# A change to a kernel

A Trainium2 kernel in raw Bass. Each change is traced through the code before it is run; then its result is given, and at the end why.

## The inputs

From the reference program:

~~~python
kernel_name = 'mk_sandwich_d2_jaxref_r8_529ce3'
~~~

The reference program's inputs, by name, type and shape:

~~~text
L0_attn_x: float32 [2, 1024, 128]
L0_attn_w_rms_mix: float32 [128]
L0_attn_w_rms_ffn: float32 [128]
L0_attn_Wg: float32 [128, 128]
L0_attn_bg: float32 [128]
L0_attn_Wv: float32 [128, 128]
L0_attn_bv: float32 [128]
L0_attn_Wd: float32 [128, 128]
L0_attn_bd: float32 [128]
L0_attn_W_gate: float32 [128, 384]
L0_attn_W_up: float32 [128, 384]
L0_attn_W_out: float32 [384, 128]
L0_ffn_Wqkv: float32 [6, 128, 3072]
L0_ffn_q_scale: float32 [6, 64]
L0_ffn_k_scale: float32 [6, 64]
L0_ffn_Wo: float32 [6, 1024, 128]
L0_ffn_ln_g: float32 [6, 128]
L0_ffn_ln_b: float32 [6, 128]
L0_ffn_W1: float32 [6, 128, 682]
L0_ffn_b1: float32 [6, 682]
L0_ffn_W2: float32 [6, 341, 128]
L0_ffn_b2: float32 [6, 128]
L1_attn_W_qkv: float32 [384, 128]
L1_attn_W_out: float32 [128, 128]
L1_ffn_gate_w: float32 [128, 8]
L1_ffn_Wg: float32 [8, 128, 256]
L1_ffn_Wu: float32 [8, 128, 256]
L1_ffn_Wd: float32 [8, 256, 128]
~~~

## The kernel

This version passes the check below. Parts that the changes do not touch are left out, as marked.

~~~python
import concourse.bass as bass
import numpy as np
from concourse import mybir
from contextlib import ExitStack
F32 = mybir.dt.float32
BF16 = mybir.dt.bfloat16
ALU = mybir.AluOpType
ACT = mybir.ActivationFunctionType
AX = mybir.AxisListType
P = 128
B, S, D = 2, 1024, 128
NT = S // P
HALF = 512
NH = S // HALF
DEPTH, HEADS, DH, WIN = 6, 16, 64, 32
PAIRS = HEADS // 2
CH = 4
CB = NT // CH
KW = WIN + P
FA = 384
FI = 341
FJ = [128, 128, FI - 256]
NE, EI, TOPK = 8, 256, 128
LH, LC = 16, 8
NEG = -2.0 ** 100
STAGES = "ABCD"
LAYERS = 6
class Flow:
    def __init__(self, ctx, nc, name):
        self.sem = ctx.enter_context(nc.semaphore(name))
        self.used = 0
    def take(self, n=1):
        self.used += n
        return self.used
    def peek(self, n):
        return self.used + n
    def settle(self, eng):
        if self.used:
            eng.sem_inc(self.sem, -self.used)
        self.used = 0
def mixed_layers_kernel(nc, a, out, stages):
    ctx = ExitStack()
    with ctx:
        def sb(name, shape, dt=F32):
            return ctx.enter_context(nc.sbuf_tensor(name, shape, dt))
        def flow(name):
            return Flow(ctx, nc, name)
        X = sb("X", [P, B * NT, D])
        XT = sb("XT", [P, B, S])
        XN = sb("XN", [P, S])
        YT = sb("YT", [P, S])
        NTOK = sb("NTOK", [P, NT, D])
        XS = sb("XS", [P, S])
        XS1 = sb("XS1", [P, S])
        ident = sb("ident", [P, P])
        identb = sb("identb", [P, P], BF16)
        bandmask = sb("bandmask", [P, 2, 2, 2 * WIN], BF16)
        minus_half = sb("minus_half", [P, 8])
        eps_tile = sb("eps_tile", [P, 4])
        NTOK1 = sb("NTOK1", [P, NT, D])
        bn, bn1 = sb("bn", [P, NT, 6]), sb("bn1", [P, NT, 6])
        mv, mv1 = sb("mv", [P, NT, 2]), sb("mv1", [P, NT, 2])
        ms, ms1 = sb("ms", [P, NT]), sb("ms1", [P, NT])
        ve, ve1 = sb("ve", [P, NT]), sb("ve1", [P, NT])
        rstd, rstd1 = sb("rstd", [P, NT]), sb("rstd1", [P, NT])
        nmr = sb("nmr", [P, NT])
        NTOKk, bnk, mvk = (NTOK, NTOK1), (bn, bn1), (mv, mv1)
        msk, vek, rstdk = (ms, ms1), (ve, ve1), (rstd, rstd1)
        WQ = sb("WQ", [P, PAIRS * 384])
        WO = sb("WO", [P, PAIRS, D])
        W1 = sb("W1", [P, 2 * FI])
        W2 = sb("W2", [P, 3, D])
        PL = sb("PL", [P, 9])
        QKS = sb("QKS", [P, 2, 256])
        COS0 = sb("COS0", [P, NT, 256])
        SIN0 = sb("SIN0", [P, NT, 256])
        COSL = sb("COSL", [P, NT, 256])
        SINL = sb("SINL", [P, NT, 256])
        COSL1 = sb("COSL1", [P, NT, 256])
        SINL1 = sb("SINL1", [P, NT, 256])
        QKT = sb("QKT", [P, 2, WIN + S])
# ... lines 82 to 88 stand in the diff
        R2 = sb("R2", [P, CB, 256])
        R2B = sb("R2B", [P, CB, 256])
        RR = sb("RR", [P, CB, 256])
        QK = sb("QK", [P, 2, CB, 2, P])
        NMX = sb("NMX", [P, 4])
        PB = sb("PB", [P, 2, 4, 2 * WIN])
        PSUMS = sb("PSUMS", [P, 2, 4])
        RO = sb("RO", [P, 2, 4])
        RKB = sb("RKB", [32 + B * NE, HALF], BF16)
        BIG = sb("BIG", [P, PAIRS * S])
        OTS = BIG[:, :].rearrange("p (h s) -> p h s", h=PAIRS)
        PS = ctx.enter_context(nc.psum_tensor("PS", [P, 8, HALF], F32))
        x_loaded, mask_loaded, stage_a_loaded, tables_loaded, wq_loaded, s_out = (
            ctx.enter_context(nc.semaphore(n)) for n in
            ("x_loaded", "mask_loaded", "stage_a_loaded", "tables_loaded", "wqkv_loaded", "out_written"))
        def bank_tiles(bank, t):
            return PS[:, bank + t // 4, (t % 4) * P:(t % 4 + 1) * P]
        made = flow("constants_made")
        W3 = BIG[:, 0:3 * D].rearrange("p (k n) -> p k n", k=3)
        WGA = BIG[:, 384:384 + FA]
        WUA = BIG[:, 768:768 + FA]
        WOA = BIG[:, 1152:1152 + FA].rearrange("p (j n) -> p j n", j=3)
        PA = BIG[:, 1536:1541]
        bandmask_f32 = BIG[:, 7168:7168 + 3 * KW].rearrange("p (m k) -> p m k", m=3)
        with nc.Block() as block:
            @block.sync
            def _(sp):
                sp.dma_start(X[:, :, :], a["x"].rearrange("(t p) d -> p t d", p=P)).then_inc(x_loaded, 16)
                sp.dma_start(bandmask_f32, a["bandmask"]).then_inc(mask_loaded, 16)
                for dst, name in ((W3, "w3"), (WGA, "wga"), (WUA, "wua"), (WOA, "woa"), (PA, "pa")):
                    sp.dma_start(dst, a[name]).then_inc(stage_a_loaded, 16)
                sp.dma_start(COS0[:, :, :], a["cos"]).then_inc(tables_loaded, 16)
                sp.dma_start(SIN0[:, :, :], a["sin"]).then_inc(tables_loaded, 16)
                scales = a["qks"][0:1, :, :].partition_broadcast(P)
                sp.dma_start(QKS[:, :, :], scales.rearrange("p o k n -> p (o k) n")).then_inc(tables_loaded, 16)
                sp.dma_start(WQ[:, :], a["wqkv"][0, :, :]).then_inc(wq_loaded, 16)
                sp.wait_ge(x_loaded, 16)
                sp.wait_ge(mask_loaded, 16)
                sp.wait_ge(stage_a_loaded, 5 * 16)
            @block.scalar
            def _(act):
                act.wait_ge(mask_loaded, 16)
                for g in range(4):
                    rows, keys = slice(WIN * g, WIN * g + WIN), slice(WIN * g, WIN * g + 2 * WIN)
                    tiles = bandmask[rows, :, :, :].rearrange("p v t k -> p (v t) k")
                    nc.scalar.activation(tiles[:, 0, :], bandmask_f32[rows, 0, keys], ACT.Copy)
                    nc.scalar.activation(tiles[:, 1:4, :], bandmask_f32[rows, 1, keys].unsqueeze(1)
                                         .to_broadcast([WIN, 3, 2 * WIN]), ACT.Copy)
            @block.gpsimd
            def _(pool):
                pool.memset(ident[:, :], 0.0).then_inc(made.sem, 1)
                pool.memset(identb[:, :], 0.0).then_inc(made.sem, 1)
                pool.memset(minus_half[:, :], -0.5)
                pool.memset(VS[0:WIN, 0, 0, :], 0.0)
                pool.memset(QKT[:, 1, 0:WIN], 0.0)
                pool.wait_ge(made.sem, made.take(2))
                for m in (ident, identb):
                    pool.affine_select(out=m[:, :], in_=m[:, :], compare_op=ALU.not_equal, fill=1.0,
                                       base=0, pattern=[[-1, P]], channel_multiplier=1)
                made.settle(pool)
        to_tokens = flow("tile_transposed_to_tokens")
        stats_in = flow("bn_stats_done")
        aggr_in = flow("mean_var_done")
        var_in = flow("variance_ready")
        rstd_in = flow("rstd_ready")
        ntok_in = flow("normalised_tile_ready")
        nfeat_in = flow("normalised_half_in_psum")
        res_in = flow("normalised_tile_for_residual")
        rstd_first = flow("rstd_of_first_part_ready")
        shift_first = flow("shift_of_first_part_ready")
        ntok_first = flow("normalised_tile_of_first_part_ready")
        class Part:
            def __init__(self, tokens=None, features=None, dst=None, scale=1.0, residual=None):
                self.tokens, self.features, self.dst = tokens, features, dst
                self.scale, self.residual = scale, residual
            def source(self, k, t):
                return self.tokens(t) if self.tokens is not None else bank_tiles(4 * k, t)
        def norm(*parts, rms=False, eps=1e-5):
            split = len(parts) > 1
            with nc.Block() as block:
# ... lines 169 to 190 left out
                def _(dve):
                    def statistics(k, part, tiles):
# ... lines 193 to 202 left out
                        if rms:
# ... lines 204 to 206 left out
                            nc.vector.scalar_tensor_tensor(ve[:, cols], ms[:, cols], eps, mv[:, cols, 1],
                                                           ALU.add, ALU.add).then_inc(var_in.sem, 1)
                        else:
                            nc.vector.tensor_scalar(ve[:, cols], mv[:, cols, 1], eps, None, ALU.add)\
# ... lines 211 to 234 left out
                    for k, part in enumerate(parts):
                        if part.residual is not None:
                            ready = ntok_first if split and k == 0 else res_in
                            dve.wait_ge(ready.sem, ready.take(NT))
                            nc.vector.tensor_tensor(part.residual, part.residual, NTOKk[k][:, :, :], ALU.add)
# ... lines 240 to 246 left out
                def _(pool):
                    for k in range(len(parts)):
                        done = rstd_first if split and k == 0 else rstd_in
                        for h in range(NH):
                            cols = slice(4 * h, 4 * h + 4)
                            pool.wait_ge(var_in.sem, var_in.take())
                            nc.gpsimd.tensor_tensor(rstdk[k][:, cols], vek[k][:, cols], minus_half[:, 0:4],
# ... lines 254 to 278 left out
        def x_tiles(b):
            return lambda t: X[:, bass.ds(b * NT + t, 1), :].rearrange("p o d -> p (o d)")
        def x_batch(b):
            return X[:, bass.ds(b * NT, NT), :]
# ... lines 283 to 285 left out
        if "A" in stages:
# ... lines 287 to 293 left out
            SGA = SQ[:, :, :, :].rearrange("p k a b -> p k (a b)")
# ... lines 295 to 304 left out
            with nc.Block() as block:
# ... lines 306 to 323 left out
                def _(dve):
                    def operands(b, h):
# ... lines 326 to 330 left out
                        nc.vector.tensor_scalar(SCA[b][:, cols], SCA[b][:, cols], 0.998, 0.001,
                                                ALU.mult, ALU.add).then_inc(scan_in.sem, 1)
                    def scan(b):
                        dve.wait_ge(scan_in.sem, scan_in.take(4))
                        nc.vector.tensor_tensor_scan(YTa[b], SCA[b], SCX[b], 0.0, ALU.mult, ALU.add)\
                            .then_inc(scan_in.sem, 1)
                    def residual(b):
                        dve.wait_ge(scan_in.sem, scan_in.take())
                        nc.vector.tensor_tensor(X1[b], YTa[b], XSa[b][:, :], ALU.add)
# ... lines 340 to 355 left out
            with nc.Block() as block:
# ... lines 357 to 391 left out
                def _(dve):
# ... lines 393 to 401 left out
                    def output(n):
                        b, cols = n // 2, slice(n % 2 * HALF, (n % 2 + 1) * HALF)
                        dve.wait_ge(ffn_in.sem, ffn_in.take())
                        nc.vector.tensor_tensor(YTa[b][:, cols], PS[:, 4 + n, :], X1[b][:, cols], ALU.add)
# ... lines 406 to 417 left out
        if "B" in stages:
# ... lines 419 to 422 left out
            SINs = [t[:, :, :].rearrange("p t (g v d) -> p t g v d", v=2, d=DH // 2) for t in SINk]
            R2s = [t[:, :, :].rearrange("p j (g v d) -> p j g v d", v=2, d=DH // 2) for t in R2k]
            RRg = RR[:, :, :].rearrange("p j (g d) -> p (j g) d", d=DH)
            QKg = [QK[:, k, :, :, :].rearrange("p j k (h d) -> p (j k h) d", d=DH) for k in range(2)]
# ... lines 427 to 429 left out
            PQ, TQ, SC, PX, PO = PS[:, 0:2, :], PS[:, 2, :], PS[:, 3:5, :], PS[:, 5, :], PS[:, 6:8, :]
# ... lines 431 to 442 left out
            sq_in = flow("squares_ready")
# ... lines 444 to 504 left out
            with nc.Block() as block:
# ... lines 506 to 564 left out
                def _(pe):
                    def project_qk(m):
# ... lines 567 to 575 left out
                        for j in range(CB):
                            t0 = (CB * c + j) * P
                            mm = nc.tensor.matmul(PQ[:, m % 2, j * 256:(j + 1) * 256],
# ... lines 579 to 646 left out
                    def step(g):
# ... lines 648 to 687 left out
                            for h in range(2):
                                nc.tensor.matmul(
                                    SC[:, h, 0:P], identb[:, :],
                                    bandmask[:, 0 if c == 0 else 1, :, :].rearrange("p t k -> p (t k)"),
                                    start=True, stop=False)
                        if there(g):
                            c = g % CH
                            pe.wait_ge(qkt_in.sem, qkt_in.take())
                            for t in range(2):
                                for w in range(4):
                                    for h in range(2):
                                        rows = slice(DH * h, DH * h + DH)
                                        t0 = window_start(c, w, t)
                                        mm = nc.tensor.matmul(
                                            SC[WIN * w:WIN * w + WIN, h, DH * t:DH * t + DH],
                                            QKT[rows, 0, WIN + t0:2 * WIN + t0],
                                            QKT[rows, 1, t0:t0 + 2 * WIN],
                                            start=False, stop=t == 1)
                            mm.then_inc(sc_in.sem, 1)
                        if there(g - 3):
                            c = (g - 3) % CH
                            if g - 3 > 0:
                                pe.wait_ge(o_free.sem, o_free.take())
                            for w in range(4):
                                for t in range(2):
                                    for h in range(2):
                                        keys = slice(2 * WIN * t, 2 * WIN * t + 2 * WIN)
                                        vals = VX if w % 2 else VS
                                        cols = 256 + P * h + WIN * w
                                        mm = nc.tensor.matmul(
                                            PO[DH * h:DH * h + DH, t, WIN * w:WIN * w + WIN],
                                            vals[keys, c, w // 2, DH * h:DH * h + DH],
                                            XB[keys, (g - 1) % CH, cols:cols + WIN],
                                            start=True, stop=True)
                            mm.then_inc(o_ps.sem, 1)
                        if ffn:
                            feed_forward(*ffn, g)
                    def settle():
                        for f in (*vs_dma, qk_in, pn_in, sc_free, qkt_in, xs_dma, wq_in, vp_in, o_free,
                                  layer_pe, shift_in, ntok_in, xn_in, gelu_free, xo_in):
                            f.settle(pe)
                    for g in range(-3, TOTAL + 4):
                        step(g)
                    pe.wait_ge(sc_free.sem, sc_free.take())
                    pe.wait_ge(o_free.sem, o_free.take())
                    pe.wait_ge(xo_in.sem, xo_in.take(NH))
                    settle()
                @block.scalar
                def _(act):
                    def feed_forward(l, b, g):
                        def shift(h):
                            act.wait_ge(x_in.sem, x_in.take())
                            first = 1 if h == 0 else 0
                            nc.scalar.activation(
                                YT[D // 2:P, h * HALF + first:(h + 1) * HALF],
                                XT[D // 2:P, b, h * HALF - 1 + first:(h + 1) * HALF - 1],
                                ACT.Copy).then_inc(shift_in.sem, 1)
                        def affine(h):
                            act.wait_ge(nfeat_in.sem, nfeat_in.take())
                            nc.scalar.activation(XN[:, h * HALF:(h + 1) * HALF], PS[:, FEAT[h], :],
                                                 ACT.Identity, scale=PL[:, 0:1], bias=PL[:, 1:2])\
                                .then_inc(xn_in.sem, 1)
                        def gelu(i):
                            w, j = FJ[i % 3], i % 3
                            act.wait_ge(gate_in.sem, gate_in.take())
                            nc.scalar.activation(GL[i % 2][0:w, :], GU[i % 2][0][0:w, :], ACT.Gelu,
                                                 bias=PL[0:w, 5 + j:6 + j]).then_inc(gelu_in.sem, 1)
                        if b == 0:
                            act.wait_ge(layer_act.sem, layer_act.take())
                        nc.scalar.activation(eps_tile[0:1, 0:1], minus_half[0:1, 0:1], ACT.Gelu)
                        shift(0)
                        affine(0)
                        shift(1)
                        if there(g + 4):
                            squares(g + 4)
                        gelu(0)
                        gelu(1)
                        affine(1)
                        for i in range(2, 6):
                            gelu(i)
# ... lines 768 to 775 stand in the diff
                        nc.scalar.activation(
                            OTS[:, pair, c * CB * P:(c + 1) * CB * P]
                            .rearrange("p (j t q) -> p t j q", j=CB, t=2),
                            PO[:, :, 0:P].rearrange("p t (j q) -> p t j q", j=CB), ACT.Copy)\
                            .then_inc(o_free.sem, 1)
                    def step(g):
                        values, probs = there(g), there(g - 2)
                        if there(g):
                            c = g % CH
                            act.wait_ge(qkt_ps.sem, qkt_ps.take())
                            nc.scalar.activation(
                                QKT[:, :, WIN + c * CB * P:WIN + (c + 1) * CB * P],
                                TQ.rearrange("p (k s) -> p k s", k=2), ACT.Copy).then_inc(qkt_in.sem, 1)
                        if there(g - 4) and not feed_forward_at(g - 1):
                            outputs(g - 4)
                        if values or probs:
                            cols = slice(0 if values else 256, 512 if probs else 256)
                            act.wait_ge(vp_ps.sem, vp_ps.take())
                            nc.scalar.activation(XB[:, g % CH, cols], PX[:, cols], ACT.Copy)\
                                .then_inc(vp_in.sem, 1)
                        if there(g + 3) and not feed_forward_at(g - 1):
                            squares(g + 3)
                        if there(g):
                            act.wait_ge(nmx_in.sem, nmx_in.take())
                            for h in range(2):
                                for t in range(2):
                                    u = 2 * h + t
                                    ex = nc.scalar.activation(PB[:, g % 2, u, :],
                                                              SC[:, h, DH * t:DH * t + DH], ACT.Exp,
                                                              bias=NMX[:, u:u + 1],
                                                              accum_out=PSUMS[:, g % 2, u:u + 1])
                            ex.then_inc(sc_free.sem, 1)
                        if feed_forward_at(g):
                            outputs(g - 3)
                            feed_forward(*feed_forward_at(g), g)
                    for g in range(-3, TOTAL + 4):
                        step(g)
                    for f in (proj_in, qkt_ps, vp_ps, o_ps, nmx_in, layer_act, x_in, nfeat_in, gate_in):
                        f.settle(act)
                @block.vector
                def _(dve):
                    def feed_forward(l, b):
                        def residual(h):
                            dve.wait_ge(wo_in.sem, wo_in.take())
                            cols = slice(h * HALF, (h + 1) * HALF)
                            nc.vector.tensor_tensor(XT[:, b, cols], XT[:, b, cols], PS[:, WOUT[h], :], ALU.add)\
                                .then_inc(x_in_dve.sem, 1)
                            dve.wait_ge(x_in_dve.sem, x_in_dve.take())
                            dve.sem_inc(x_in.sem, 1)
                            nc.vector.tensor_copy(YT[0:D // 2, cols], XT[0:D // 2, b, cols])\
                                .then_inc(shift_in.sem, 1)
                        def statistics(h):
                            dve.wait_ge(to_tokens.sem, to_tokens.take())
                            for t, tile in tokens_of(h):
                                nc.vector.bn_stats(bn[:, t, :], tile).then_inc(stats_in.sem, 1)
                            for t, tile in tokens_of(h):
                                dve.wait_ge(stats_in.sem, stats_in.take())
                                nc.vector.bn_aggr(mv[:, t, :], bn[:, t, :]).then_inc(aggr_in.sem, 1)
                            dve.wait_ge(aggr_in.sem, aggr_in.take(4))
                            nc.vector.tensor_scalar(ve[:, 4 * h:4 * h + 4], mv[:, 4 * h:4 * h + 4, 1],
                                                    1e-5, None, ALU.add).then_inc(var_in.sem, 1)
                        def normalise(h):
                            dve.wait_ge(rstd_in.sem, rstd_in.take())
                            for t, tile in tokens_of(h):
                                nc.vector.tensor_scalar(NTOK[:, t, :], tile, mv[:, t, 0:1],
                                                        rstd[:, t:t + 1], ALU.subtract, ALU.mult)\
                                    .then_inc(ntok_in.sem, 1)
                        def gated(i):
                            h, j, w = i // 3, i % 3, FJ[i % 3]
                            dve.wait_ge(gelu_in.sem, gelu_in.take())
                            dve.wait_ge(up_in.sem, up_in.take())
                            nc.vector.scalar_tensor_tensor(
                                HB[0:w, j, h * HALF:(h + 1) * HALF], GU[i % 2][1][0:w, :],
                                PL[0:w, 2 + j:3 + j], GL[i % 2][0:w, :], ALU.add, ALU.mult)\
                                .then_inc(gelu_free.sem, 1)
                        def add_out(h):
                            dve.wait_ge(wo_in.sem, wo_in.take())
                            cols = slice(h * HALF, (h + 1) * HALF)
                            nc.vector.scalar_tensor_tensor(XT[:, b, cols], PS[:, DOWN[h], :], PL[:, 8:9],
                                                           XT[:, b, cols], ALU.add, ALU.add)\
                                .then_inc(xo_in.sem, 1)
                        if b == 0:
                            dve.wait_ge(layer_dve.sem, layer_dve.take())
                        residual(0)
                        statistics(0)
                        normalise(0)
                        residual(1)
                        statistics(1)
                        gated(0)
                        normalise(1)
                        for i in range(1, 4):
                            gated(i)
                        add_out(0)
                        gated(4)
                        gated(5)
                        add_out(1)
                    def step(g):
                        if there(g + 2):
                            l, b, pair, c = where(g + 2)
                            t = slice(CB * c, CB * c + CB)
                            qk = PQ[:, g % 2, :].rearrange("p (j n) -> p j n", j=CB)
                            qk5 = qk.rearrange("p j (g v d) -> p j g v d", v=2, d=DH // 2)
                            if (g + 2) % (B * SLOT) == 0:
                                if l > 0:
                                    dve.wait_ge(table_in.sem, table_in.take(2))
                                if 0 < l < LAYERS - 1:
# ... lines 882 to 888 stand in the diff
                            dve.wait_ge(sc_free.sem, g)
                            nc.vector.reciprocal(RO[:, k, :], PSUMS[:, k, :]).then_inc(ro_in.sem, 1)
                        if there(g + 2):
                            nc.vector.tensor_tensor(
                                R2s[g % 2].rearrange("p j g v d -> p (j g) v d"),
                                qk5[:, :, :, ::-1, :].rearrange("p j g v d -> p (j g) v d"),
                                SINs[l % 2][:, t, :, :, :].rearrange("p j g v d -> p (j g) v d"), ALU.mult)\
                                .then_inc(rot_in.sem, 1)
                        if there(g - 1):
                            dve.wait_ge(ro_in.sem, ro_in.take())
                            nc.vector.tensor_tensor(
                                PB[:, k, :, :], PB[:, k, :, :],
                                RO[:, k, :].unsqueeze(2).to_broadcast([P, 4, 2 * WIN]), ALU.mult)\
                                .then_inc(pn_in.sem, 1)
                        def maxima():
                            dve.wait_ge(sc_in.sem, sc_in.take())
                            nc.vector.tensor_reduce(
                                NMX[:, :].rearrange("p (h t) -> p h t", h=2),
                                SC[:, :, 0:P].rearrange("p h (t k) -> p h t k", t=2),
                                AX.X, ALU.max, negate=True).then_inc(nmx_in.sem, 1)
                        tail = feed_forward_at(g - 1)
                        if there(g) and not tail:
                            maxima()
                        if there(g + 1):
                            dve.wait_ge(rr_in.sem, rr_in.take())
                            nc.vector.scalar_tensor_tensor(QKg[(g + 1) % 2], RN[:, (g + 1) % 2, :].unsqueeze(2)
                                                           .to_broadcast([P, 8, DH]), 1e12, RRg,
                                                           ALU.min, ALU.mult)\
                                .then_inc(qk_in.sem, 1)
                        if tail:
                            feed_forward(*tail)
                            if there(g):
                                maxima()
                    for g in range(-3, TOTAL + 4):
                        step(g)
                    for f in (rr_in, table_in, sq_in, sc_in, ro_in, layer_dve, wo_in, x_in_dve, to_tokens,
                              stats_in, aggr_in, rstd_in, gelu_in, up_in):
                        f.settle(dve)
                @block.gpsimd
                def _(pool):
                    def feed_forward(l, b):
                        def inverse_deviation(h):
                            pool.wait_ge(var_in.sem, var_in.take())
                            nc.gpsimd.tensor_tensor(rstd[:, 4 * h:4 * h + 4], ve[:, 4 * h:4 * h + 4],
                                                    minus_half[:, 0:4], ALU.pow).then_inc(rstd_in.sem, 1)
                        tables = b == 0 and l + 1 < LAYERS
                        if tables:
                            pool.wait_ge(qks_in.sem, qks_in.take())
                            make_table(nc.gpsimd, l + 1, 0)
                        for h in range(NH):
                            inverse_deviation(h)
                        if tables:
                            make_table(nc.gpsimd, l + 1, 1)
                    def step(g):
                        if there(g + 1):
                            pool.wait_ge(rot_in.sem, rot_in.take())
                            if g + 1 > 0:
                                pool.wait_ge(qk_in.sem, g + 1)
                            nc.gpsimd.tensor_tensor(RR[:, :, :], R1k[(g + 1) % 2][:, :, :], R2k[(g + 1) % 2][:, :, :],
                                                    ALU.add)\
# ... lines 949 to 955 stand in the diff
                    for g in range(-3, TOTAL + 4):
                        step(g)
                    for f in (rot_in, n2_in, var_in, qks_in):
                        f.settle(pool)
            norm(*[Part(features=XT[:, b, :], residual=x_batch(b)) for b in range(B)])
        if "C" in stages:
            WC = BIG[:, 0:384]
            WOC = BIG[:, 384:512]
            HM = BIG[:, 512:516]
            BDM = BIG[:, 640:768]
            CAU = BIG[:, 768:896]
            QM = BIG[:, 3200:3200 + S].rearrange("p (t j s) -> p t j s", j=4, s=P)
            AM = [r[:, :, :].rearrange("p a b -> p (a b)").rearrange("p (g n) -> p g n", g=4)
                  for r in (COS0, XT)]
            ONES = SIN0[:, 4:8, :].rearrange("p a b -> p (a b)")
            CMASK = SQ[:, 0, :, :].rearrange("p g d -> p (g d)").rearrange("p (j n) -> p j n", n=P)
            VM = [r[:, :, :].rearrange("p a b -> p (a b)").rearrange("p (j n) -> p j n", n=P)
                  for r in (R1, R2)]
            layer_c = flow("stage_c_weights_in")
            qv_ps = flow("qv_tile_in_psum")
            qv_in = flow("qv_tile_copied")
            qv_free = flow("qv_bank_copied")
            k_ps = flow("k_in_psum")
            kmx_in = flow("k_max_ready")
            ke_in = flow("k_exp_ready")
            ke_pe = flow("k_exp_ready_for_transposes")
            z_in = flow("k_cumulated")
            qs_in = flow("q_softmax_step")
            qe_in = flow("q_shifted")
            qx_in = flow("q_exp_ready")
            qn_in = flow("q_normalised")
            qt_ps = flow("q_transposed")
            ket_in = flow("k_token_major_ready")
            qp_in = flow("q_scaled_ready")
            kt_ps = flow("k_transposed")
            qm_in = flow("q_by_head_ready")
            qm_used = flow("q_by_head_used")
            a_ps = flow("scores_in_psum")
            a_in = flow("scores_masked")
            st_ps = flow("state_update_in_psum")
            bdt_in = flow("state_update_masked")
            bd_in = flow("state_ready")
            oc_ps = flow("linear_out_in_psum")
            vm_in = flow("values_masked")
            vm_used = flow("masked_values_used")
            oct_in = flow("linear_out_feature_major")
            yc_ps = flow("projection_in_psum")
            with nc.Block() as block:
                @block.sync
                def _(sp):
                    for dst, n in ((WC, "wc"), (WOC, "woc"), (HM, "headmask"), (BDM, "blockdiag"),
                                   (CAU, "causal"), (CMASK, "colmask")):
                        sp.dma_start(dst, a[n]).then_inc(layer_c.sem, 16)
                    sp.wait_ge(layer_c.sem, layer_c.take(96))
                    layer_c.settle(sp)
                @block.vector
                def _(dve):
                    nc.vector.memset(ONES, 1.0)
            SINGLE = "p a b -> p (a b)"
            KEk = [r[:, 0:4, :].rearrange(SINGLE) for r in (COSL, COSL1)]
            ZRk = [r[:, 4:8, :].rearrange(SINGLE) for r in (COSL, COSL1)]
            KETk = [r[:, 0:4, :].rearrange("p a (c n) -> p (a c) n", n=P) for r in (SINL, SINL1)]
            QPk = [r[:, 4:8, :].rearrange(SINGLE) for r in (SINL, SINL1)]
            QVk = [BIG[:, o:o + NT * 256].rearrange("p (t n) -> p t n", n=256) for o in (1152, 4224)]
            SQ8k = [q[:, :, 0:P].rearrange("p t (h c) -> p t h c", c=LC) for q in QVk]
            BDk = [[BIG[:, o:o + P] for o in offsets] for offsets in ((896, 7296), (7424, 7552))]
            BDTk = [BIG[:, o:o + P] for o in (1024, 7680)]
            XBC = XB[:, :, :].rearrange("p c n -> p (c n)")
            XNk, ZEk, YTk = (XN[:, :], XBC[:, 0:S]), (XS, XS1), (YT[:, :], XS[:, :])
            OCTk = [SIN0[:, 0:4, :].rearrange(SINGLE), XN[:, :]]
            qk3 = [(r[:, 0, 0:P], r[:, 0, P:2 * P], r[:, 1, 0:P]) for r in (RR, R1B)]
            norm(*[Part(tokens=x_tiles(b), dst=XNk[b]) for b in range(B)])
            with nc.Block() as block:
                @block.tensor
                def _(pe):
                    def keys(b):
                        for h in range(NH):
                            mm = nc.tensor.matmul(PS[:, h, :], WC[:, 256:384], XNk[b][:, h * HALF:(h + 1) * HALF],
                                                  start=True, stop=True)
                        mm.then_inc(k_ps.sem, 1)
# ... lines 1036 to 1100 left out
                def _(dve):
                    def max_k(b):
                        dve.wait_ge(k_ps.sem, k_ps.take())
                        nc.vector.tensor_reduce(NMX[:, b:b + 1], PS[:, 0:2, :], AX.XY, ALU.max, negate=True)\
                            .then_inc(kmx_in.sem, 1)
                    def shift_q(b):
                        qh = qk3[b][0].rearrange("p (t h) -> p t h", h=LH)
                        dve.wait_ge(qv_in.sem, qv_in.take())
                        nc.vector.tensor_reduce(qh, SQ8k[b], AX.X, ALU.max).then_inc(qs_in.sem, 1)
# ... lines 1110 to 1116 left out
                    def cumulate_k(b):
                        dve.wait_ge(ke_in.sem, ke_in.take())
                        nc.vector.tensor_tensor_scan(ZRk[b], ONES, KEk[b], 0.0, ALU.mult, ALU.add)\
                            .then_inc(z_in.sem, 1)
                    def normalise_q(b):
                        qsum, qr = qk3[b][1:]
                        dve.wait_ge(qx_in.sem, qx_in.take())
                        nc.vector.tensor_reduce(qsum.rearrange("p (t h) -> p t h", h=LH), SQ8k[b], AX.X, ALU.add)\
# ... lines 1125 to 1135 left out
                    def invert_z(b):
                        dve.wait_ge(z_in.sem, z_in.take())
                        nc.vector.tensor_scalar(ZEk[b][:, :], ZRk[b], 1e-9, None, ALU.add).then_inc(z_in.sem, 1)
# ... lines 1139 to 1163 left out
            with nc.Block() as block:
# ... lines 1165 to 1218 left out
                def _(dve):
                    for i in range(TILES):
# ... lines 1221 to 1231 left out
                        if i < TILES - B:
# ... lines 1233 to 1236 left out
                            nc.vector.tensor_tensor(BDk[b][(t + 1) % 2], BDk[b][t % 2], BDTk[b], ALU.add)\
# ... lines 1238 to 1277 left out
        if "D" in stages:
# ... lines 1279 to 1298 left out
            SGD, GSD, HD, HTD = SQ[:, 0, 0:4, :].rearrange("p a b -> p (a b)"), R1[:, 0, :], \
# ... lines 1300 to 1347 left out
            with nc.Block() as block:
# ... lines 1349 to 1364 left out
                def _(dve):
# ... lines 1366 to 1368 left out
                    for b in range(B):
                        dve.wait_ge(lg_ps.sem, lg_ps.take())
                        nc.vector.tensor_reduce(msk[b][:, :], pl[b], AX.X, ALU.max).then_inc(lg_in.sem, 1)
# ... lines 1372 to 1375 left out
                    for b in range(B):
                        dve.wait_ge(lx_in.sem, lx_in.take())
                        nc.vector.tensor_reduce(vek[b][:, :], LEk[b], AX.X, ALU.add).then_inc(lg_in.sem, 1)
# ... lines 1379 to 1387 left out
            with nc.Block() as block:
# ... lines 1389 to 1410 left out
                def _(dve):
# ... lines 1412 to 1438 left out
                    nc.vector.tensor_reduce(LEAST, MERGED, AX.X, ALU.min).then_inc(top_in.sem, 1)
                    nc.vector.tensor_reduce(TAKEN, AHEAD, AX.X, ALU.add).then_inc(top_in.sem, 1)
# ... lines 1441 to 1443 left out
                    nc.vector.tensor_scalar(OFFSET[second, :], TAKEN[second, :], -1.0, float(TOPK),
                                            ALU.mult, ALU.add).then_inc(top_in.sem, 1)
                    dve.wait_ge(top_in.sem, top_in.take(3))
                    nc.vector.tensor_reduce(COUNT, ABOVE, AX.X, ALU.add).then_inc(top_in.sem, 1)
                    nc.vector.tensor_tensor_scan(PREFIX, ONESD, EQUAL, 0.0, ALU.mult, ALU.add).then_inc(top_in.sem, 1)
# ... lines 1449 to 1454 left out
                    nc.vector.tensor_tensor(SEL, ABOVE, EQUAL, ALU.add).then_inc(top_in.sem, 1)
                    dve.wait_ge(top_in.sem, top_in.take())
                    nc.vector.tensor_tensor_scan(PREFIX, ONESD, SEL, 0.0, ALU.mult, ALU.add).then_inc(top_in.sem, 1)
                    dve.wait_ge(top_in.sem, top_in.take())
                    nc.vector.scalar_tensor_tensor(RK, PREFIX, OFFSET, SEL, ALU.add, ALU.mult).then_inc(rk_in.sem, 1)
                    nc.vector.scalar_tensor_tensor(RKB[:, :], PREFIX, OFFSET, SEL, ALU.add, ALU.mult)
# ... lines 1461 to 1602 left out
        with nc.Block() as block:
            @block.sync
            def _(sp):
                sp.dma_start(out.rearrange("(t p) d -> p t d", p=P), X[:, :, :]).then_inc(s_out, 16)
                sp.wait_ge(s_out, 16)
def _rotary_tables():
    f = np.float32
    half = np.arange(0, DH, 2, dtype=f)
    inv_freq = (f(1.0) / f(10000.0) ** (half / f(DH))).astype(f)
    t = np.arange(S, dtype=f)
    freqs = t[:, None] * inv_freq[None, :]
    base = ((half + f(0.4 * DH)) / f(1.4 * DH)).astype(f)
# ... lines 1615 to 1630 left out
def kernel(**inputs):
# ... lines 1632 to 1642 left out
    swapped = qks.reshape(DEPTH, 4, 2, DH // 2)[:, :, ::-1].reshape(DEPTH, 256)
# ... lines 1644 to 1681 left out
~~~

## The check

Each version is built for the chip and then run in the instruction-level simulator with its race detector on. The run must end, and the outputs must be finite and agree with the reference within bounds. A version can fail by a data race, a semaphore race, a deadlock, NaN or inf, wrong values, a read of memory that it has not written, or a refusal by the build. The simulator fills memory that was never written with NaN and refuses most reads of bytes that still belong to an earlier tile.

## Change 1, to the kernel above

~~~diff
--- before.py
+++ after.py
@@ -82,7 +82,7 @@
         XB = sb("XB", [P, CH, 512])
         VS = sb("VS", [P, CH, CB, P])
         SQ = sb("SQ", [P, 2, 8, DH])
-        N2 = sb("N2", [P, 2, 8])
+        N2 = sb("N2", [P, 4, 8])
         RN = sb("RN", [P, 2, 8])
         R1 = sb("R1", [P, CB, 256])
         R1B = sb("R1B", [P, CB, 256])
@@ -768,8 +768,10 @@
                         nc.scalar.activation(eps_tile[0:1, 1:2], minus_half[0:1, 0:1], ACT.Exp)
                     def squares(m):
                         act.wait_ge(proj_in.sem, proj_in.take())
-                        nc.scalar.activation(SQ[:, m % 2, :, :].rearrange("p g d -> p (g d)"),
-                                             PQ[:, m % 2, :], ACT.Square).then_inc(sq_in.sem, 1)
+                        nc.scalar.activation(SQ[:, m % 2, 7, :], PQ[:, m % 2, 7 * DH:], ACT.Square,
+                                             accum_out=N2[:, m % 4, 7:8])
+                        nc.scalar.activation(SQ[:, m % 2, 0:7, :].rearrange("p g d -> p (g d)"),
+                                             PQ[:, m % 2, 0:7 * DH], ACT.Square).then_inc(sq_in.sem, 1)
                     def outputs(m):
                         l, b, pair, c = where(m)
                         act.wait_ge(o_ps.sem, o_ps.take())
@@ -882,7 +884,7 @@
                                     dve.sem_inc(qks_free.sem, 1)
                             dve.wait_ge(sq_in.sem, sq_in.take())
                             nc.vector.tensor_tensor(R1k[g % 2][:, :, :], qk, COSk[l % 2][:, t, :], ALU.mult)
-                            nc.vector.tensor_reduce(N2[:, g % 2, :], SQ[:, g % 2, :, :], AX.X, ALU.add)\
+                            nc.vector.tensor_reduce(N2[:, (g + 2) % 4, 0:7], SQ[:, g % 2, 0:7, :], AX.X, ALU.add)\
                                 .then_inc(n2_in.sem, 1)
                         k = (g - 1) % 2
                         if there(g - 1):
@@ -949,7 +951,7 @@
                                 .then_inc(rr_in.sem, 1)
                         if there(g + 2):
                             pool.wait_ge(n2_in.sem, n2_in.take())
-                            nc.gpsimd.tensor_tensor(RN[:, g % 2, :], N2[:, g % 2, :], minus_half[:, :],
+                            nc.gpsimd.tensor_tensor(RN[:, g % 2, :], N2[:, (g + 2) % 4, :], minus_half[:, :],
                                                     ALU.pow)
                         if feed_forward_at(g - 1):
                             feed_forward(*feed_forward_at(g - 1))
~~~

### Trace

1. The diff, hunk by hunk.
 - `N2` grows from `[P, 2, 8]` to `[P, 4, 8]`, 64 bytes more per partition.
 - `squares(m)` becomes two activations. The first squares group 7 of PSUM bank `m % 2` into `SQ[:, m % 2, 7, :]`, with `accum_out=N2[:, m % 4, 7:8]`. The second squares groups 0 to 6 and carries `sq_in`.
 - The VectorE reduce writes `N2[:, (g + 2) % 4, 0:7]` from `SQ[:, g % 2, 0:7, :]` and keeps `n2_in`.
 - The GpSimd `pow` reads `N2[:, (g + 2) % 4, :]` into `RN[:, g % 2, :]`.

2. Space and shapes. The printed tensors sum to roughly 186 KiB against about 208 KiB usable, and growth is 64 bytes. `PQ[:, m % 2, 7 * DH:]` is columns 448 to 511 of a 512-column bank, so 64 elements match `SQ[..., 7, :]`. Columns 0 to 447 match 7 groups of 64. The reduce turns `[P, 7, 64]` into `[P, 7]`, and the target has 7 columns. ScalarE may read PSUM and write SBUF, and the accumulator target is `[P, 1]` fp32. All operands are legal.

3. Do the slots agree? ScalarE at step g calls `squares(g + 3)`, or `squares(g + 4)` inside the feed-forward. VectorE and GpSimd at step g handle m = g + 2.
 - First trip, m = 0: ScalarE at g = -3 writes slot 0; VectorE and GpSimd at g = -2 use (0) % 4 = 0.
 - Middle, m = 9: ScalarE writes 9 % 4 = 1; at g = 7 the others use 1, and SQ half 7 % 2 equals 9 % 2.
 - Last, m = TOTAL - 1: the same index on each engine.
 The slots coincide. Columns 0 to 6 come from VectorE and column 7 from ScalarE, so all eight are written before the `pow`.

4. Is column 7 visible to GpSimd, given that the first activation has no increment? `sq_in` rides on the second activation. The Trainium skill's PSUM page states that ScalarE's queue is strict FIFO and that engine-attached updates fire on completion, so the later activation's increment follows the earlier one. The same dependence is exercised in `ex.then_inc(sc_free.sem, 1)`, where four accumulator columns are published by the last activation. VectorE then runs `dve.wait_ge(sq_in.sem, sq_in.take())` before the reduce, the reduce increments `n2_in`, and GpSimd runs `pool.wait_ge(n2_in.sem, n2_in.take())`. The chain is transitive: ScalarE, VectorE, GpSimd.

5. Can ScalarE overwrite slot m % 4 before the `pow` of m has read it? The `pow` has no increment. It runs at GpSimd step m - 2; at step m - 1 the RR add for m follows and increments `rr_in`. The skill's GPSIMD page has each core take its instructions in turn and completion need all eight cores, so that add's completion covers the `pow`. VectorE at step m - 1 waits on `rr_in`, writes `QKg`, and increments `qk_in`. PE's transposes of that QK tile feed `qkt_ps`; their own wait is in left-out lines, but PE settles `qk_in` and the tile is VectorE's output. ScalarE at step m waits on `qkt_ps` under `if there(g)`.
 - Ordinary rewrite: `squares(m + 4)` at ScalarE step m + 1, after `qkt_ps` of m + 1.
 - Early rewrite: `squares(g + 4)` in the feed-forward at g = m, which is called at the end of step m, after `qkt_ps` of m.
 Both stand behind the `pow` of m. Four slots leave enough distance.

6. VectorE's own rewrite of columns 0 to 6 for m occurs at its step m - 2; it waited on `rr_in` for m - 4 at step m - 5. Ordered.

7. PSUM bank sharing: VectorE's `R1k` multiply reads the same PQ bank. It stands after the `sq_in` wait, and that increment is on the last of the two activations, so both reads are over. The first activation stands after `proj_in`, covering both.

8. SQ reuse: group 7 of SQ is no longer read here, and groups 0 to 6 keep their earlier waits. The second activation writes no accumulator, so nothing disturbs column 7.

9. Values: does the accumulator start fresh? Consecutive Exp calls give one separate sum per `PSUMS` column, which the softmax needs, so each call yields its own sum. Column 7 becomes the fp32 sum of 64 squares, the same quantity as before up to summation order.

10. Semaphore counts: one `sq_in`, one `n2_in` per m as before; no wait was removed.

11. The riskiest access is the unsignalled accumulator write into `N2[:, m % 4, 7:8]`. Its read is closed by `sq_in` then `n2_in`; its rewrite is closed by `act.wait_ge(qkt_ps.sem, qkt_ps.take())`. No fault was found, so the forecast is a pass.

Verdict before the run: it passes the check (chance of passing: 91 in 100).

### Result

The version passed the check. It also gave the right result on a Trainium2 chip.

## Why change 1 passed

A near version read memory that it had not written, or went out of bounds:

~~~text
RuntimeError: Attempt to read data for sbuf tensor N2 (id: 46) accessed memory that's partially uninitialized
~~~

From that version to this one:

~~~diff
--- before.py
+++ after.py
@@ -885,5 +885,5 @@
                             dve.wait_ge(sq_in.sem, sq_in.take())
                             nc.vector.tensor_tensor(R1k[g % 2][:, :, :], qk, COSk[l % 2][:, t, :], ALU.mult)
-                            nc.vector.tensor_reduce(N2[:, g % 4, 0:7], SQ[:, g % 2, 0:7, :], AX.X, ALU.add)\
+                            nc.vector.tensor_reduce(N2[:, (g + 2) % 4, 0:7], SQ[:, g % 2, 0:7, :], AX.X, ALU.add)\
                                 .then_inc(n2_in.sem, 1)
                         k = (g - 1) % 2
@@ -952,5 +952,5 @@
                         if there(g + 2):
                             pool.wait_ge(n2_in.sem, n2_in.take())
-                            nc.gpsimd.tensor_tensor(RN[:, g % 2, :], N2[:, g % 4, :], minus_half[:, :],
+                            nc.gpsimd.tensor_tensor(RN[:, g % 2, :], N2[:, (g + 2) % 4, :], minus_half[:, :],
                                                     ALU.pow)
                         if feed_forward_at(g - 1):
~~~

The riskiest point is that two engines now fill one `N2` row: ScalarE puts column 7 in slot `m % 4`, VectorE puts columns 0 to 6 in slot `(g + 2) % 4`, and GpSimd reads all eight. VectorE and GpSimd handle m = g + 2, so the indices meet. For m = 0, `squares(0)` writes slot 0, and at g = -2 the others use 0.

In the near version they used `g % 4`, which is 2 in Python for g = -2. The reduce filled columns 0 to 6 of slot 2, while column 7 had gone to slot 0. That fits "accessed memory that's partially uninitialized" on `N2`. The message names the tensor only; likely the reader is the first `pow`. The slot rule is the code's.

Column 7 has no increment of its own. The second activation carries `sq_in`, and the Trainium skill's PSUM page gives ScalarE a strict FIFO queue with updates on completion. `sq_in` and then `n2_in` carry it to GpSimd.

The rewrite by `squares(m + 4)` comes at the earliest in the feed-forward of step m, after `act.wait_ge(qkt_ps.sem, qkt_ps.take())`. The `pow` of m precedes that through `rr_in` and `qk_in`; the PE wait in between is not printed.

The trace in hindsight. The forecast was right. Step 3 decided it: slots 0, 0 and 0 for m = 0, and 1 on each engine for m = 9 at g = 7, which is exactly what the near version broke. Step 2's "roughly 186 KiB" recounts to 190,188 bytes for the printed tensors, after growth. Step 5 rested on PE's left-out wait on `qk_in`, as it said. Step 4's doubt about the unsignalled accumulator write is settled for the simulator by the pass, and the right result on the chip agrees with it in that run.

To carry over. When one column of a pipelined buffer moves to another engine and the slot count changes, evaluate every engine's slot index for the same item, starting with the negative first trips. Then check that the last instruction of the new writer carries the signal.
